# A change to a kernel

A Trainium2 kernel in Tile for eight cores. Each change is traced through the code before it is run; then its result is given, and at the end why.

## The inputs

The reference program's inputs, by name, type and shape, before any split over the cores:

~~~text
x: bfloat16 [4, 64, 64, 256]
L0_conv_in_w: bfloat16 [256, 256]
L0_conv_in_b: bfloat16 [256]
L0_conv_out_w: bfloat16 [256, 256]
L0_conv_out_b: bfloat16 [256]
L0_conv_off_w: bfloat16 [256, 144]
L0_conv_off_b: bfloat16 [144]
L0_conv_mask_w: bfloat16 [256, 72]
L0_conv_mask_b: bfloat16 [72]
L0_conv_dw_k: bfloat16 [256, 1, 3, 3]
L0_conv_bn_g: bfloat16 [256]
L0_conv_bn_b: bfloat16 [256]
L0_conv_bn_m: bfloat16 [256]
L0_conv_bn_v: bfloat16 [256]
L1_attn_Wt: bfloat16 [256, 32]
L1_attn_Wx: bfloat16 [32, 256]
L1_attn_bh: bfloat16 [32]
L1_attn_Wa: bfloat16 [32, 1]
L1_attn_ba: bfloat16 [1]
L1_ffn_attention_mask: bfloat16 [8, 1, 1, 4096]
L1_ffn_wr: bfloat16 [256, 1]
L1_ffn_br: bfloat16 [1]
L1_ffn_w1: bfloat16 [256, 1024]
L1_ffn_b1: bfloat16 [1024]
L1_ffn_w2: bfloat16 [1024, 256]
L1_ffn_b2: bfloat16 [256]
~~~

## The kernel

This version passes the check below. Parts that the changes do not touch are left out, as marked.

~~~python
# ... lines 1 to 3 stand in the diff
from concourse.kernels.custom_comms.mesh import tile_mesh_allgather_device
from concourse.kernels.custom_comms.operand import DstId, remote_transfer
from concourse.kernels.custom_comms.subchip_allgather import plan as plan_pairs
from concourse.libnrt import PhysicalAddress
F32 = mybir.dt.float32
BF = mybir.dt.bfloat16
AF = mybir.ActivationFunctionType
ALU = mybir.AluOpType
AX = mybir.AxisListType
PSUM = bass.MemoryType.PSUM
CORES = [list(range(8))]
def input_shard_spec():
    return {"x": (("core_a", "core_b"), None, None, None)}
def _sign_tables():
    sg = np.zeros((32, 4, 128), np.float32)
    for t, parts in enumerate((((0, 7, 0),), ((7, 7, 0),), ((14, 6, 0), (20, 6, 64)), ((26, 6, 0), (26, 6, 64)))):
        for u0, m, r0 in parts:
            for r in range(1 << m):
                for i in range(m):
                    sg[u0 + i, t, r0 + r] = 1.0 if (r >> i) & 1 else -1.0
    return sg
SQUARES = "PDPDPDDDPPPPDAAPDPPDPPDPDPDPPPPPDPDPDPDD"
def plan(squares, nch=8, yb=10, qb=4, ab=8, pb=5):
    ndu, rows, g_at, inf = 8, 16, 20, 1e9
# ... lines 28 to 33 left out
    free = dict(PE=0.0, ACT=0.0, DVE=0.0, POOL=0.0)
    dbank, nbank = [0.0] * 3, [0.0] * 3
    h = dict.fromkeys(("D", "RS", "A", "P", "N", "M", "T", "C", "EV", "X", "AV", "AP", "GM", "GE", "F"), 0)
    fsteps = (("PE", 0.3), ("DVE", 2.4), ("ACT", 0.3), ("DVE", 1.2), ("PE", 0.5), ("DVE", 0.5), ("PE", 0.3), ("DVE", 1.0))
    end, held, out, exp_set = {}, {}, [], False
    E = lambda *t: end.get(t, inf)
    while True:
# ... lines 41 to 61 left out
        if f < nch * 8:
            eng, d = fsteps[f % 8]
# ... lines 64 to 66 left out
            if not (f % 8 == 2 and exp_set):
                c.append((eng, r, -1, d, ("F", f)))
# ... lines 69 to 76 left out
        if u < nch * rows:
            r = E("C", 10 * (u // 2) + (4, 9)[u % 2])
            if u // 2 >= ab:
                r = max(r, E("X", u // 2 - ab))
            c.append(("ACT", r, 1, 0.478, ("EV", u)))
        j = h["X"]
        if j < nch * ndu and E("EV", j // ndu * rows + rows - 1) < inf:
# ... lines 84 to 96 left out
        for k, eng, d in (("T", "DVE", 0.6), ("A", "ACT", 0.947), ("P", "POOL", 2.15)):
            s = sq["D" if k == "T" else k]
            if h[k] < len(s):
                p = s[h[k]]
                c.append((eng, E("M", 2 * p + 1) if k == "T" else E("RS", 2 * p + 1), 0 if k != "A" else 2, d, (k, p)))
# ... lines 102 to 106 left out
        st, _, eng, d, t = min(c)
        k, i = t
        if k in ("X", "GE") and not exp_set:
            exp_set = True
            st += 1.283
        free[eng] = st + d
        fin = end[t] = st + d + lat
        out.append((st, t))
# ... lines 115 to 137 left out
def kernel(tc, ins, outs):
# ... lines 139 to 141 left out
    V = nc.vector
    bf = lambda a: np.ascontiguousarray(a).astype(ml_dtypes.bfloat16)
    pid = nc.partition_id()
    half = pid % 2
    partner = (pid // 2) * 2 + (1 - half)
# ... lines 147 to 167 left out
    with tc.tile_pool(name="const", bufs=1) as cp:
        ident = cp.tile([128, 128], BF, name="ident")
        identf = cp.tile([128, 128], F32, name="identf")
        edge_t = cp.tile([128, 4], F32, name="edge_t")
        row0 = cp.tile([128, 128], BF, name="row0")
        ones_f = cp.tile([128, 128], F32, name="ones_f")
        eps5 = cp.tile([128, 1], F32, name="eps5")
        t_sb = cp.tile([128, 16, 256], F32, name="t_sb")
        V.memset(row0[:], 0.0)
        V.memset(row0[0:1, :], 1.0)
        V.memset(ones_f[:], 1.0)
        V.memset(eps5[:], 1e-5)
        f = attn_prepare(tc, ins, locals(), cp)
        conv_phase(tc, ins, locals(), f)
        attn_ffn(tc, ins, out, locals(), f)
def conv_phase(tc, ins, e, f):
    nc = tc.nc
    V = nc.vector
    G = nc.gpsimd
    act = nc.scalar.activation
    mm = nc.tensor.matmul
# ... lines 189 to 197 stand in the diff
                    eng = nc.sync if h == 0 else nc.scalar
                    src = x[0, bass.ds(base + h * 16 + q * 8, 8), :, :].rearrange("y x c -> x y c")
# ... lines 200 to 225 stand in the diff
        for kk in range(2):
            src = ins["L0_conv_out_w"][:].rearrange("(g c) o -> c g o", c=32)[kk * 16 : kk * 16 + 16]
            G.dma_start(outw[:, kk, :], src)
# ... lines 229 to 263 stand in the diff
            first = True
            for ti, tt in enumerate((xo, xt)):
                for y in range(16):
                    for k in range(2):
                        last = ti == 1 and y == 15 and k == 1
                        ch = tt[:, y, k * 128 : k * 128 + 128]
                        mm(gram[:, k, :], ch, ch, start=first, stop=last, skip_group_check=True)
                        mm(sums[:, k : k + 1], ch, onec[:], start=first, stop=last, skip_group_check=True)
                        first = False
                if ti == 0:
# ... lines 274 to 281 stand in the diff
            mm(gs[:].rearrange("p a b -> p (a b)"), bdt[:], st[:].rearrange("p a b -> p (a b)"), start=True, stop=True)
# ... lines 283 to 298 stand in the diff
                for h in range(2):
                    for k in range(2):
                        dst = xnT[:, k, 2 + h * 16 + yb * 8 : 2 + h * 16 + yb * 8 + 8, 2:66]
                        if k == 0:
                            act(dst, tps[k][yb][:, :, h, :], AF.Identity, bias=sc[:, k, 1:2], scale=sc[:, k, 0:1])
                        else:
                            V.tensor_scalar(dst, tps[k][yb][:, :, h, :], sc[:, k, 0:1], sc[:, k, 1:2], ALU.mult, ALU.add)
                if yb == 0:
# ... lines 307 to 316 stand in the diff
                G.tensor_copy(omw[:, k, xy], offw[:, k].rearrange("p (g k t) -> p t k g", g=8, t=2)[:, xy])
            G.tensor_copy(omw[:, k, 2], mskw[:, k].rearrange("p (g k) -> p k g", g=8))
        for xy in range(2):
            G.tensor_copy(omb[0:1, xy], rows[:, 0:144].rearrange("p (g k t) -> p t k g", g=8, t=2)[:, xy])
# ... lines 321 to 332 stand in the diff
                    for t in range(9):
# ... lines 334 to 340 stand in the diff
                    y = yp * 2 + yy
                    for k in range(2):
                        mm(ops[:, yy, :], x1T[:, k, y].rearrange("p h x -> p (h x)"), omw[:, k].rearrange("p a b g -> p (a b g)"), start=(k == 0 and yy == 0), stop=False, skip_group_check=True)
                    mm(ops[:, yy, :], row0[:], omb[:].rearrange("p a b g -> p (a b g)"), start=False, stop=True, skip_group_check=True)
                act(OM[:, yp * 2 : yp * 2 + 2].rearrange("p y a b -> p y (a b)"), ops[:], AF.Copy)
# ... lines 346 to 358 stand in the diff
                o2, ml = OM[:, ys, 0:2, :], OM[:, ys, 2, :]
                mx = pw.tile([128, 8, 8], F32, name="mx")
                me = pw.tile(S3, F32, name="me")
                kg = lambda a: a.rearrange("p y (k g) -> p y g k", g=8)
                k9 = lambda a: a.rearrange("p y (k g) -> p y k g", g=8)
                bc = lambda a: a[:].unsqueeze(2).to_broadcast([128, 8, 9, 8])
                V.tensor_reduce(mx[:], kg(ml), AX.X, ALU.max)
                V.tensor_tensor(k9(me[:]), k9(ml), bc(mx), ALU.subtract)
                act(me[:], me[:], AF.Exp)
                hat = pw.tile([128, 3, 8, 2, 72], BF, name="hat")
                ab = pw.tile([128, 8, 2, 72], F32, name="ab")
                act(ab[:], o2, AF.Abs)
                act(hat[:, 0], o2, AF.Relu, scale=-1.0)
                act(hat[:, 2], o2, AF.Relu)
                act(hat[:, 1], ab[:], AF.Identity, scale=-1.0, bias=1.0)
                V.tensor_reduce(mx[:], kg(me[:]), AX.X, ALU.add)
# ... lines 375 to 388 stand in the diff
                        V.tensor_tensor(wv, wv, p_[:, ey].rearrange("p y (a q) -> p a y q", a=3), ALU.add)
                for i, d in enumerate((1, 3, 0, 4)):
                    s = d - 2
                    for h in range(2):
                        a, n = h * 64 + max(0, s), 64 - abs(s)
                        eng = (nc.sync, nc.scalar)[h]
                        eng.dma_start(Wsh[a : a + n, d, ys], W[a - s : a - s + n, d, ys])
            for rc in (0, 2):
                dwconv(rc)
            for yp in range(4):
                offsets(yp)
            for rc in (1, 3):
# ... lines 401 to 424 stand in the diff
                def accumulate(d, tf):
                    for j in range(4):
# ... lines 427 to 454 stand in the diff
                                mm(ops2[:, y2, :], ztb[:, y, k, :], outw[:, k, :], start=(k == 0 and y2 == 0), stop=False, skip_group_check=True)
# ... lines 456 to 462 stand in the diff
        for arm in tc.SwitchCoreId([mybir.EngineType.Pool], n=4 * 128):
            me = plan_pairs(2, arm.node_id_4 & 1)[arm.pa.phys]
            (w,) = [w for w in me.writes if w.dst != arm.pa.phys]
            pa = PhysicalAddress.from_phys(w.dst)
            cc.remote_dma_fused([remote_transfer(dst_ids=[DstId(rid=pa.rid, pnc=pa.pnc)], dma_engine_mask=w.engines, remote_sem=cc.sems[0].sem, src=src, dst=dst)])
        cc.wait_inc(cc.sems[0], 8, acquire=[dst])
        cc.wait_inc(cc.sems[1], passed.remote_sem_inc(), acquire=[dst])
def attn_prepare(tc, ins, e, po):
    nc = tc.nc
    V = nc.vector
    act = nc.scalar.activation
    mm = nc.tensor.matmul
    ident, eps5, t_sb = (e[k] for k in ("ident", "eps5", "t_sb"))
    KV = po.tile([128, 2, 2560], BF, name="KV")
    KVP = po.tile([128, 2, 2560], BF, name="KVP")
    qhl = po.tile([128, 2, 512], BF, name="qhl")
    sgt = po.tile([128, 4, 128], BF, name="sgt")
    wq = po.tile([128, 2, 64], BF, name="wq")
    wk = po.tile([128, 2, 64], BF, name="wk")
# ... lines 482 to 487 stand in the diff
            nc.sync.dma_start(sgt[i * 64 : i * 64 + 64].rearrange("p a b -> p (a b)"), e["d_sg"][:])
        wt = pool.tile([128, 2, 32], BF, name="wt", bufs=1)
        nc.sync.dma_start(wt[:], ins["L1_attn_Wt"][:].rearrange("(k p) u -> p k u", p=128))
        wx = pool.tile([32, 256], BF, name="wx", bufs=1)
        nc.sync.dma_start(wx[:], ins["L1_attn_Wx"][:])
        bh = pool.tile([128, 1], BF, name="bh", bufs=1)
        for i in range(4):
            nc.sync.dma_start(bh[i * 32 : i * 32 + 32, :], ins["L1_attn_bh"][:].unsqueeze(1))
        nc.sync.dma_start(wa[:], ins["L1_attn_Wa"][:])
# ... lines 497 to 511 stand in the diff
        for i in range(4):
            V.bn_stats(st[:, i, :], t_sb[:, c * 4 + i, :])
# ... lines 514 to 534 stand in the diff
                mm(dst[r, :], w_[:, k, :], lnT[:, k, :], start=k == 0, stop=k == 1, skip_group_check=True)
        if c % 2 == 1:
            hi = KV[:, hh, 2048:2560]
            act(hi, keep["k"][:], AF.Copy)
            for o in (32, 96):
                V.tensor_tensor(hi[o : o + 32], keep["k"][o : o + 32], hi[o : o + 32], ALU.subtract)
            pair_send(tc, KVP[:, hh, :], KV[:, hh, :])
            hi = qhl[:, hh, :]
# ... lines 543 to 555 stand in the diff
        wr = pb.tile([128, 2], BF, name="wr")
        nc.sync.dma_start(wr[:], ins["L1_ffn_wr"][:].rearrange("(k p) o -> p (k o)", p=128))
        br = pb.tile([128, 1], BF, name="br")
        nc.sync.dma_start(br[:], ins["L1_ffn_br"][:].unsqueeze(0).to_broadcast([128, 1]))
        brf = pb.tile([128, 1], F32, name="brf")
        V.tensor_copy(brf[:], br[:])
        b1 = pb.tile([128, 8], BF, name="b1")
        nc.sync.dma_start(b1[:], ins["L1_ffn_b1"][:].rearrange("(k p) -> p k", p=128))
        b1f = pb.tile([128, 8], F32, name="b1f")
        V.tensor_copy(b1f[:], b1[:])
        b2 = pb.tile([128, 256], BF, name="b2")
# ... lines 567 to 588 stand in the diff
    nc = tc.nc
    V = nc.vector
    act = nc.scalar.activation
    mm = nc.tensor.matmul
    G = nc.gpsimd
    ident, ones_f, eps5, t_sb = (e[k] for k in ("ident", "ones_f", "eps5", "t_sb"))
    KV, KVP, Fq, FqN, Fk, sgt, lnT2, wsb, wr, brf = (f[k] for k in ("KV", "KVP", "Fq", "FqN", "Fk", "sgt", "lnT2", "wsb", "wr", "brf"))
    yb, qb, ab, pb = 10, 4, 8, 5
    order = plan(SQUARES, 8, yb, qb, ab, pb)[0]
    mode = lambda p: SQUARES[p % len(SQUARES)]
    dual = lambda p: p % 5 in (1, 2, 4)
    with (
        tc.tile_pool(name="py", bufs=yb) as py,
        tc.tile_pool(name="pq", bufs=qb) as pq,
        tc.tile_pool(name="pA", bufs=ab) as pA,
        tc.tile_pool(name="pP", bufs=pb) as pP,
        tc.tile_pool(name="pacc", bufs=2) as pacc,
        tc.tile_pool(name="pln", bufs=1) as pln,
        tc.tile_pool(name="psD", bufs=3, space=PSUM) as psD,
        tc.tile_pool(name="psN", bufs=3, space=PSUM) as psN,
        tc.tile_pool(name="psA", bufs=1, space=PSUM) as psA,
        tc.manual_schedule(engines={mybir.EngineType.PE, mybir.EngineType.Activation, mybir.EngineType.DVE, mybir.EngineType.Pool}),
    ):
        T = {}
# ... lines 613 to 616 left out
        def product(kind, pool, rhs, i):
            p = i // 2
            c, r = p // 40, p % 5
            todo = [i, i + 1] if dual(p) else [i]
            tiles = [pool.tile([128, 512], F32, name=kind) for _ in todo]
            for k, tl in zip(todo, tiles):
                T[(kind, k)] = tl
            for j in range(2):
                for k, tl in zip(todo, tiles):
                    h = k % 2
                    kp = (p // 5 % 8) * 2 + ((0, 0, h, 1, 1)[r])
                    hk, b = kp // 8, (kp % 8) * 2 + j
                    t = (h, 2, 3, h, 2)[r]
                    rows = slice(h * 64, h * 64 + 64) if dual(p) else slice(0, 128)
                    mm(tl[:, j * 256 : j * 256 + 256], Fk[hk][rows, t, b * 128 : b * 128 + 128], rhs[rows, t, c * 256 : c * 256 + 256], start=j == 0, stop=j == 1, skip_group_check=True)
        def finish(c, s):
            qs = slice(c * 2, c * 2 + 2)
            if s == 0:
                den = T["den"] = psN.tile([128, 512], F32, name="N")
                acc = T[("acc", c)]
                for q in range(2):
                    for n in range(4):
                        mm(den[:, q : q + 1], acc[:, n // 2, (n % 2) * 256 + q * 128 : (n % 2) * 256 + q * 128 + 128], ones_f[:, 0:1], start=(q == 0 and n == 0), stop=n == 3, skip_group_check=True)
            elif s == 1:
                rd = pln.tile([128, 2], F32, name="rd")
                V.reciprocal(rd[:], T["den"][:, 0:2])
                st = pln.tile([128, 2, 6], F32, name="st")
                mv = T["mv"] = pln.tile([128, 2, 2], F32, name="mv")
                for q in range(2):
                    V.scalar_tensor_tensor(t_sb[:, c * 2 + q, :], T[("av", c)][:, q, :], rd[:, q : q + 1], t_sb[:, c * 2 + q, :], ALU.mult, ALU.add)
                for q in range(2):
                    V.bn_stats(st[:, q, :], t_sb[:, c * 2 + q, :])
                for q in range(2):
                    V.bn_aggr(mv[:, q, :], st[:, q, :])
            elif s == 2:
                rs = T["rs"] = pln.tile([128, 2], F32, name="rs")
                act(rs[:], T["mv"][:, :, 1], AF.Abs_reciprocal_sqrt, bias=eps5[:])
            elif s == 3:
                mv, rs = T["mv"], T["rs"]
                nw = pln.tile([128, 2], F32, name="nw")
                V.tensor_tensor(nw[:], rs[:], rs[:], ALU.mult)
                V.scalar_tensor_tensor(nw[:], mv[:, :, 1], eps5[:], nw[:], ALU.add, ALU.mult)
                V.tensor_scalar(nw[:], nw[:], -0.5, 1.5, ALU.mult, ALU.add)
                V.tensor_tensor(rs[:], rs[:], nw[:], ALU.mult)
                l2 = T["l2"] = pln.tile([128, 2, 256], BF, name="l2")
                for q in range(2):
                    V.tensor_scalar(l2[:, q, :], t_sb[:, c * 2 + q, :], mv[:, q, 0:1], rs[:, q : q + 1], ALU.subtract, ALU.mult)
            elif s == 4:
                tp = T["tp"] = psN.tile([128, 4, 128], BF, name="N")
                for q in range(2):
                    for k in range(2):
                        nc.tensor.transpose(tp[:, k * 2 + q, :], T["l2"][:, q, k * 128 : k * 128 + 128], ident[:])
            elif s == 5:
                V.tensor_copy(lnT2[:, :, qs, :].rearrange("p k q t -> p k (q t)"), T["tp"][:].rearrange("p (k q) t -> p k (q t)", k=2))
            elif s == 6:
                wp = T["wp"] = psN.tile([128, 2], F32, name="N")
                for q in range(2):
                    for k in range(2):
                        mm(wp[:, q : q + 1], lnT2[:, k, c * 2 + q, :], wr[:, k : k + 1], start=(q == 0 and k == 0), stop=k == 1, skip_group_check=True)
            else:
                V.tensor_scalar(wsb[:, qs], T["wp"][:], brf[:], None, ALU.add)
                V.tensor_tensor(t_sb[:, qs, :], t_sb[:, qs, :], T["l2"][:], ALU.add)
        for k, i in order:
            p = i // 2
            if k == "D":
                product("D", psD, Fq, i)
            elif k == "N":
                product("N", psN, FqN, i)
# ... lines 685 to 689 left out
            elif k == "P":
                G.tensor_tensor(T[("y", i)][:], T[("y", i)][:], T[("y", i)][:], ALU.mult)
            elif k == "M":
                Q = fetch("Q", p, pq, [128, 2, 512], BF)
                V.tensor_tensor(Q[:, i % 2, :], T.pop(("N", i))[:], T[("y", p)][:, i % 2, :], ALU.mult)
            elif k == "T":
                V.tensor_tensor(T[("Q", i)][:], T[("Q", i)][:], T[("y", i)][:], ALU.mult)
            elif k == "C":
                al = fetch("al", i // 5, psA, [128, 512], F32)
                mm(al[:], ident[:], T[("Q", p)][:, i % 2, :], start=i % 5 == 0, stop=i % 5 == 4)
            elif k == "EV":
                A = fetch("A", p, pA, [128, 2, 512], F32)
                act(A[:, i % 2, :], T.pop(("al", i))[:], AF.Copy)
            elif k == "X":
                P = fetch("P", i, pP, [128, 2, 512], BF)
                act(P[:], T.pop(("A", i))[:], AF.Exp)
            elif k == "AP":
                acc = fetch("acc", i // 8, pacc, [128, 2, 512], F32)
                if i % 8 == 0:
                    G.tensor_copy(acc[:], T[("P", i)][:])
                else:
                    G.tensor_tensor(acc[:], acc[:], T[("P", i)][:], ALU.add)
            elif k == "AV":
                av = fetch("av", i // 8, psA, [128, 2, 256], F32)
                for n in range(4):
                    kp = (i % 8) * 2 + n // 2
                    b = (kp % 8) * 2 + n % 2
                    vv = (KV, KVP)[kp // 8][:, b // 8, (b % 8) * 256 : (b % 8) * 256 + 256]
                    for q in range(2):
                        o = (n % 2) * 256 + q * 128
                        mm(av[:, q, :], T[("P", i)][:, n // 2, o : o + 128], vv, start=(i % 8 == 0 and n == 0 and q == 0), stop=(i % 8 == 7 and n == 3), skip_group_check=True)
            elif k == "GM":
                D = T[("G", i)] = psD.tile([128, 512], F32, name="D")
                r = slice((i % 2) * 64, (i % 2) * 64 + 64)
                mm(D[:], sgt[r, i // 4, :], KVP[r, i % 4 // 2, 2048:2560], start=True, stop=True)
            elif k == "GE":
                act(Fk[1][:, i // 4, (i % 4) * 512 : (i % 4) * 512 + 512], T.pop(("G", i))[:], AF.Exp)
            elif k == "F":
                finish(i // 8, i % 8)
def ffn(tc, ins, out, e, f):
    nc = tc.nc
    V = nc.vector
    act = nc.scalar.activation
    mm = nc.tensor.matmul
    t_sb, ones_f, row0, identf, pid = (e[k] for k in ("t_sb", "ones_f", "row0", "identf", "pid"))
    lnT2, wsb, b1f, b2 = (f[k] for k in ("lnT2", "wsb", "b1f", "b2"))
    J = 31
    with tc.tile_pool(name="pf", bufs=1) as pf, tc.tile_pool(name="pg", bufs=2) as pg, tc.tile_pool(name="ps6", bufs=2, space=PSUM) as ps6:
        w1 = pf.tile([128, 2, 1024], BF, name="w1")
        nc.scalar.dma_start(w1[:], ins["L1_ffn_w1"][:].rearrange("(k p) o -> p k o", p=128))
        w2 = pf.tile([128, 8, 256], BF, name="w2")
        nc.scalar.dma_start(w2[:], ins["L1_ffn_w2"][:].rearrange("(k p) o -> p k o", p=128))
# ... lines 742 to 748 left out
        for c in range(4):
            for hc in range(8):
                hp = ps6.tile([128, 512], F32, name="hp")
                for k in range(2):
                    mm(hp[:], w1[:, k, hc * 128 : hc * 128 + 128], lnT2[:, k, c * 4 : c * 4 + 4, :].rearrange("p y t -> p (y t)"), start=k == 0, stop=k == 1)
                act(hT[:, hc, c * 512 : c * 512 + 512], hp[:], AF.Gelu_apprx_tanh, bias=b1f[:, hc : hc + 1])
# ... lines 755 to 759 left out
        V.tensor_scalar(mm2[:, 1:2], mm2[:, 1:2], -1.0, None, ALU.mult)
        tr = ps6.tile([2, 128], F32, name="sp")
        nc.tensor.transpose(tr[:], mm2[:], identf[:])
        ex = pf.tile([2, 1], F32, name="ex")
        V.tensor_reduce(ex[:], tr[:], AX.X, ALU.max)
        d2 = pf.tile([2, 2], F32, name="d2")
        V.tensor_scalar(d2[:], identf[0:2, 0:2], ex[:], None, ALU.mult)
        bb = ps6.tile([128, 2], F32, name="sp")
        mm(bb[:], ones_f[0:2, :], d2[:], start=True, stop=True)
# ... lines 769 to 772 left out
        V.tensor_tensor(rng[:], tmp1[:, 0:1], tmp1[:, 1:2], ALU.add)
        V.tensor_scalar(lo[:], tmp1[:, 1:2], -1.0, None, ALU.mult)
        for it in range(6):
            V.tensor_scalar(rng[:], rng[:], 1.0 / 32, None, ALU.mult)
            thr = pg.tile([128, J], F32, name="thr")
            V.tensor_scalar(thr[:], jt[:], rng[:], lo[:], ALU.mult, ALU.add)
            cmp = pg.tile([128, J, 32], F32, name="cmp")
            V.tensor_tensor(cmp[:], wall[:].unsqueeze(1).to_broadcast([128, J, 32]), thr[:].unsqueeze(2).to_broadcast([128, J, 32]), ALU.is_gt)
            cnt = pg.tile([128, J], F32, name="cnt")
            V.tensor_reduce(cnt[:], cmp[:], AX.X, ALU.add)
# ... lines 783 to 793 left out
        for c in range(4):
# ... lines 795 to 802 left out
            for r in range(8):
                for h in range(2):
                    row = (r % 2) * 32 + h * 16 + c * 4
                    dst = out[r // 2, row : row + 4, :, :].rearrange("y x c -> x y c")
                    eng = nc.sync if h == 0 else nc.scalar
                    eng.dma_start(dst, og[c][h * 64 : h * 64 + 64, r, :].rearrange("p (y c) -> p y c", y=4))
~~~

## The check

Each version is built for the chip and then run in the instruction-level simulator with its race detector on. The run must end, and the outputs must be finite and agree with the reference within bounds. A version can fail by a data race, a semaphore race, a deadlock, NaN or inf, wrong values, a read of memory that it has not written, or a refusal by the build. The simulator fills memory that was never written with NaN and refuses most reads of bytes that still belong to an earlier tile. Tile gives a tile its slot at its first write; tiles of one tag take their slots in the order in which the code first writes them, while other ready work may be reordered; a deadlock over slots is found when the kernel is built.

## Change 1, to the kernel above

~~~diff
--- before.py
+++ after.py
@@ -1,3 +1,4 @@
+from contextlib import ExitStack
 import numpy as np
 import ml_dtypes
 from concourse import bass, mybir
@@ -189,9 +190,13 @@
     half, pid = e["half"], e["pid"]
     ident, identf, row0, edge_t, eps5, t_sb = (e[k] for k in ("ident", "identf", "row0", "edge_t", "eps5", "t_sb"))
     x = ins["x"]
-    with tc.tile_pool(name="pa", bufs=1) as pa:
+    with ExitStack() as stack:
+        pa = stack.enter_context(tc.tile_pool(name="pa", bufs=1))
+        pw = stack.enter_context(tc.tile_pool(name="pw", bufs=1))
+        inner = stack.enter_context(ExitStack())
+        pi = inner.enter_context(tc.tile_pool(name="pi", bufs=1))
         xo = pa.tile([128, 16, 256], BF, name="xo")
-        xt = pa.tile([128, 16, 256], BF, name="xt")
+        xt = pi.tile([128, 16, 256], BF, name="xt")
         for tt, base in ((xo, half * 32), (xt, 32 - half * 32)):
             for q in range(2):
                 for h in range(2):
@@ -200,26 +205,26 @@
                     eng.dma_start(tt[h * 64 : h * 64 + 64, q * 8 : q * 8 + 8, :], src)
         nc.scalar.dma_start(ident[:], e["d_id"][:])
         nc.scalar.dma_start(identf[:], e["d_idf"][:])
-        bdt = pa.tile([128, 128], F32, name="bdt")
+        bdt = pi.tile([128, 128], F32, name="bdt")
         nc.scalar.dma_start(bdt[:], e["d_bd"][:])
         shift = pa.tile([128, 5, 128], BF, name="shift")
         nc.sync.dma_start(shift[:].rearrange("p d q -> p (d q)"), e["d_shift"][:])
-        bnp = pa.tile([128, 4, 2], BF, name="bnp")
-        dwk = pa.tile([128, 2, 9], BF, name="dwk")
+        bnp = pi.tile([128, 4, 2], BF, name="bnp")
+        dwk = pi.tile([128, 2, 9], BF, name="dwk")
         for i, nm in enumerate(("v", "g", "m", "b")):
             G.dma_start(bnp[:, i, :], ins["L0_conv_bn_" + nm][:].rearrange("(k p) -> p k", p=128))
             if i == 0:
                 G.dma_start(dwk[:], ins["L0_conv_dw_k"][:].rearrange("(k p) a h w -> p k (a h w)", p=128))
         G.dma_start(edge_t[:], e["d_edge"][bass.ds(pid, 1), :, :].rearrange("a p c -> (a p) c"))
-        inw = pa.tile([128, 2, 256], BF, name="inw")
+        inw = pi.tile([128, 2, 256], BF, name="inw")
         G.dma_start(inw[:], ins["L0_conv_in_w"][:].rearrange("(k p) o -> p k o", p=128))
-        inb = pa.tile([128, 256], BF, name="inb")
-        G.dma_start(inb[:], ins["L0_conv_in_b"][:].unsqueeze(0).to_broadcast([128, 256]))
-        offw = pa.tile([128, 2, 144], BF, name="offw")
+        inb = pi.tile([1, 256], BF, name="inb")
+        G.dma_start(inb[:], ins["L0_conv_in_b"][:].unsqueeze(0))
+        offw = pi.tile([128, 2, 144], BF, name="offw")
         G.dma_start(offw[:], ins["L0_conv_off_w"][:].rearrange("(k p) o -> p k o", p=128))
-        mskw = pa.tile([128, 2, 72], BF, name="mskw")
+        mskw = pi.tile([128, 2, 72], BF, name="mskw")
         G.dma_start(mskw[:], ins["L0_conv_mask_w"][:].rearrange("(k p) o -> p k o", p=128))
-        rows = pa.tile([1, 216], BF, name="rows")
+        rows = pi.tile([1, 216], BF, name="rows")
         G.dma_start(rows[:, 0:144], ins["L0_conv_off_b"][:].unsqueeze(0))
         G.dma_start(rows[:, 144:216], ins["L0_conv_mask_b"][:].unsqueeze(0))
         outw = pa.tile([128, 2, 256], BF, name="outw")
@@ -229,35 +234,33 @@
         outb = pa.tile([128, 256], BF, name="outb")
         G.memset(outb[:], 0.0)
         G.dma_start(outb[0:1, :], ins["L0_conv_out_b"][:].unsqueeze(0))
-        xnT = pa.tile([128, 2, 36, 68], BF, name="xnT")
+        xnT = pi.tile([128, 2, 36, 68], BF, name="xnT")
         for sl in (xnT[:, :, :, 0:2], xnT[:, :, :, 66:68]):
             V.memset(sl, 0.0)
-        x1T = pa.tile([128, 2, 16, 2, 64], BF, name="x1T")
+        x1T = pi.tile([128, 2, 16, 2, 64], BF, name="x1T")
         W = pa.tile([128, 5, 16, 5, 8], BF, name="W")
         Wsh = pa.tile([128, 5, 16, 5, 8], BF, name="Wsh")
         G.memset(W[:], 0.0)
         G.memset(Wsh[:], 0.0)
-        bns = pa.tile([128, 2], F32, name="bns")
-        bnb = pa.tile([128, 2], F32, name="bnb")
+        bns = pi.tile([128, 2], F32, name="bns")
+        bnb = pi.tile([128, 2], F32, name="bnb")
         act(bns[:], bnp[:, 0, :], AF.Sqrt, bias=eps5[:])
         V.reciprocal(bns[:], bns[:])
         V.tensor_tensor(bns[:], bns[:], bnp[:, 1, :], ALU.mult)
         V.tensor_tensor(bnb[:], bns[:], bnp[:, 2, :], ALU.mult)
         V.tensor_tensor(bnb[:], bnp[:, 3, :], bnb[:], ALU.subtract)
-        ksc = pa.tile([128, 2, 9], F32, name="ksc")
+        ksc = pi.tile([128, 2, 9], F32, name="ksc")
         V.tensor_tensor(ksc[:], dwk[:], bns[:].unsqueeze(2).to_broadcast([128, 2, 9]), ALU.mult)
-        diag = pa.tile([128, 2, 9, 128], BF, name="diag")
+        diag = pi.tile([128, 2, 9, 128], BF, name="diag")
         for k in range(2):
             for t in range(9):
                 V.tensor_scalar(diag[:, k, t, :], ident[:], ksc[:, k, t : t + 1], None, ALU.mult)
-        with tc.tile_pool(name="pst", bufs=1, space=PSUM) as pst:
-            f["setup"](pst, pa)
-        sc = pa.tile([128, 2, 2], F32, name="sc")
+        sc = pi.tile([128, 2, 2], F32, name="sc")
         with tc.tile_pool(name="ps0", bufs=1, space=PSUM) as ps0:
             gram = ps0.tile([128, 2, 128], F32, name="gram")
             sums = ps0.tile([128, 2], F32, name="sums")
             gs = ps0.tile([128, 2, 2], F32, name="gs")
-            onec = pa.tile([128, 1], BF, name="onec")
+            onec = pi.tile([128, 1], BF, name="onec")
             V.memset(onec[:], 1.0)
             tps = [[ps0.tile([128, 8, 2, 64], BF, name=f"tp{k}{yb}") for yb in range(2)] for k in range(2)]
             tqs = ps0.tile([128, 2, 4, 2, 64], BF, name="tqs")
@@ -274,8 +277,8 @@
                     for y in range(16):
                         for k in range(2):
                             nc.tensor.transpose(tps[k][y // 8][:, y % 8].rearrange("p h x -> p (h x)"), xo[:, y, k * 128 : k * 128 + 128], ident[:])
-            st = pa.tile([128, 2, 2], F32, name="st")
-            junk = pa.tile([128, 128], F32, name="junk")
+            st = pi.tile([128, 2, 2], F32, name="st")
+            junk = pi.tile([128, 128], F32, name="junk")
             for k in range(2):
                 V.tensor_copy(st[:, k, 0:1], sums[:, k : k + 1])
                 V.scalar_tensor_tensor(junk[:], gram[:, k, :], 1.0, identf[:], ALU.mult, ALU.mult, accum_out=st[:, k, 1:2])
@@ -283,16 +286,16 @@
             for k in range(2):
                 for i, y in enumerate((14, 15, 0, 1)):
                     nc.tensor.transpose(tqs[:, k, i].rearrange("p h x -> p (h x)"), xt[:, y, k * 128 : k * 128 + 128], ident[:])
-            gsb = pa.tile([128, 2, 2], F32, name="gsb")
+            gsb = pi.tile([128, 2, 2], F32, name="gsb")
             V.tensor_copy(gsb[:], gs[:])
-            var = pa.tile([128, 2], F32, name="var")
+            var = pi.tile([128, 2], F32, name="var")
             V.tensor_tensor(var[:], gsb[:, :, 0], gsb[:, :, 0], ALU.mult)
             V.tensor_tensor(var[:], gsb[:, :, 1], var[:], ALU.subtract)
             V.tensor_scalar(var[:], var[:], 0.0, None, ALU.max)
             act(var[:], var[:], AF.Sqrt, bias=eps5[:])
             V.reciprocal(sc[:, :, 0], var[:])
             V.scalar_tensor_tensor(sc[:, :, 1], gsb[:, :, 0], -1.0, sc[:, :, 0], ALU.mult, ALU.mult)
-            sct = pa.tile([128, 2, 2, 2], F32, name="sct")
+            sct = pi.tile([128, 2, 2, 2], F32, name="sct")
             for i in range(2):
                 V.tensor_scalar(sct[:, i], sc[:], edge_t[:, i : i + 1], None, ALU.mult)
             for yb in range(2):
@@ -307,10 +310,16 @@
                     for k in range(2):
                         act(xnT[:, k, 0:2, 2:66], tqs[:, k, 0:2, 1, :], AF.Identity, bias=sct[:, 0, k, 1:2], scale=sct[:, 0, k, 0:1])
                         V.tensor_scalar(xnT[:, k, 34:36, 2:66], tqs[:, k, 2:4, 0, :], sct[:, 1, k, 0:1], sct[:, 1, k, 1:2], ALU.mult, ALU.add)
-        omw = pa.tile([128, 2, 3, 9, 8], BF, name="omw")
-        omb = pa.tile([128, 3, 9, 8], BF, name="omb")
-        inwp = pa.tile([128, 2, 32, 8], BF, name="inwp")
-        bias = pa.tile([128, 3, 32, 8], F32, name="bias")
+        with tc.tile_pool(name="pst", bufs=1, space=PSUM) as pst:
+            f["setup"](pst, pi)
+        omw = pi.tile([128, 2, 3, 9, 8], BF, name="omw")
+        omb = pi.tile([128, 3, 9, 8], BF, name="omb")
+        inwp = pi.tile([128, 2, 32, 8], BF, name="inwp")
+        inbp = pi.tile([128, 32, 8], BF, name="inbp")
+        G.memset(inbp[:], 0.0)
+        rowe = pi.tile([128, 2, 128], BF, name="rowe")
+        for i in range(2):
+            G.tensor_scalar(rowe[:, i], row0[:], edge_t[:, i : i + 1], None, ALU.mult)
         G.memset(omb[:], 0.0)
         for k in range(2):
             for xy in range(2):
@@ -321,12 +330,11 @@
         G.tensor_copy(omb[0:1, 2], rows[:, 144:216].rearrange("p (g k) -> p k g", g=8))
         for k in range(2):
             G.tensor_copy(inwp[:, k].rearrange("p c g -> p g c"), inw[:, k].rearrange("p (g c) -> p g c", g=8))
-        G.tensor_copy(bias[:, 1].rearrange("p c g -> p g c"), inb[:].rearrange("p (g c) -> p g c", g=8))
-        for i in (0, 2):
-            G.tensor_scalar(bias[:, i], bias[:, 1], edge_t[:, 2 + i // 2 : 3 + i // 2], None, ALU.mult)
+        G.tensor_copy(inbp[0:1].rearrange("p c g -> p g c"), inb[:].rearrange("p (g c) -> p g c", g=8))
         OM = pa.tile([128, 16, 3, 72], F32, name="OM")
         xp = pa.tile([128, 20, 32, 8], BF, name="xp")
-        with tc.tile_pool(name="ps2", bufs=2, space=PSUM) as ps2, tc.tile_pool(name="pw", bufs=1) as pw:
+        ps2 = inner.enter_context(tc.tile_pool(name="ps2", bufs=2, space=PSUM))
+        if True:
             def dwconv(rc):
                 for k in range(2):
                     cps = ps2.tile([128, 8, 64], F32, name="cps")
@@ -334,7 +342,7 @@
                         dy, dx = t // 3 - 1, t % 3 - 1
                         mm(cps[:], diag[:, k, t, :], xnT[:, k, rc * 8 + 2 + dy : rc * 8 + 10 + dy, 2 + dx : 66 + dx], start=t == 0, stop=t == 8)
                     y0 = (rc % 2) * 8
-                    act(x1T[:, k, y0 : y0 + 8, rc // 2, :], cps[:], AF.Silu, bias=bnb[:, k : k + 1])
+                    e["silu"] = act(x1T[:, k, y0 : y0 + 8, rc // 2, :], cps[:], AF.Silu, bias=bnb[:, k : k + 1])
             def offsets(yp):
                 ops = ps2.tile([128, 2, 216], F32, name="ops")
                 for yy in range(2):
@@ -346,13 +354,16 @@
             def project(rb):
                 xpp = ps2.tile([128, 4, 256], F32, name="xpp")
                 for r4 in range(4):
-                    for k in range(2):
+                    r = rb * 4 + r4
+                    for k in range(3):
                         for h in range(2):
-                            mm(xpp[h * 64 : h * 64 + 64, r4, :], xnT[:, k, rb * 4 + r4 + 16 * h, 2:66], inwp[:, k].rearrange("p c g -> p (c g)"), start=(k == 0 and r4 % 2 == 0), stop=k == 1, skip_group_check=True)
-                for r2 in range(2):
-                    b = {0: 0, 9: 2}.get(rb * 2 + r2, 1)
-                    rr = rb * 4 + r2 * 2
-                    V.tensor_tensor(xp[:, rr : rr + 2].rearrange("p r c g -> p r (c g)"), xpp[:, r2 * 2 : r2 * 2 + 2, :], bias[:, b].rearrange("p c g -> p (c g)").unsqueeze(1).to_broadcast([128, 2, 256]), ALU.add)
+                            o_ = xpp[h * 64 : h * 64 + 64, r4, :]
+                            if k < 2:
+                                mm(o_, xnT[:, k, r + 16 * h, 2:66], inwp[:, k].rearrange("p c g -> p (c g)"), start=(k == 0 and r4 % 2 == 0), stop=False, skip_group_check=True)
+                            else:
+                                one = rowe[:, 0] if h == 0 and r < 2 else rowe[:, 1] if h == 1 and r >= 18 else row0[:]
+                                mm(o_, one[:, 0:64], inbp[:].rearrange("p c g -> p (c g)"), start=False, stop=True, skip_group_check=True)
+                act(xp[:, rb * 4 : rb * 4 + 4].rearrange("p r c g -> p (r c g)"), xpp[:].rearrange("p r c -> p (r c)"), AF.Copy)
             def weights(yh):
                 ys = slice(yh * 8, yh * 8 + 8)
                 S3 = [128, 8, 72]
@@ -375,14 +386,14 @@
                 V.reciprocal(mx[:], mx[:])
                 V.tensor_tensor(k9(me[:]), k9(me[:]), bc(mx), ALU.mult)
                 far = pw.tile(S3, F32, name="far")
-                V.tensor_tensor(far[:], ab[:, :, 0, :], ab[:, :, 1, :], ALU.max)
+                G.tensor_tensor(far[:], ab[:, :, 0, :], ab[:, :, 1, :], ALU.max)
                 mb = pw.tile(S3, BF, name="mb")
                 V.scalar_tensor_tensor(mb[:], far[:], 1.0, me[:], ALU.is_lt, ALU.mult)
                 A = pw.tile([128, 3, 8, 72], BF, name="A")
                 for ey in range(3):
                     V.tensor_tensor(A[:, ey], mb[:], hat[:, ey, :, 1, :], ALU.mult)
                 for ex in range(3):
-                    p_ = pw.tile([128, 3, 8, 72], BF, name=f"p{ex}")
+                    p_ = pw.tile([128, 3, 8, 72], BF, name=f"p{ex % 2}")
                     V.tensor_tensor(p_[:], A[:], hat[:, ex, :, 0, :].unsqueeze(1).to_broadcast([128, 3, 8, 72]), ALU.mult)
                     for ey in range(3):
                         wv = W[:, ex : ex + 3, ys, ey : ey + 3, :].rearrange("p a y b g -> p a y (b g)")
@@ -401,24 +412,23 @@
                 dwconv(rc)
             for yp in range(4, 8):
                 offsets(yp)
-            for rb in range(3):
+            weights(0)
+            for rb in range(5):
                 project(rb)
-            weights(0)
-            for rb in range(3, 5):
-                project(rb)
-            weights(1)
+            pre = nc.scalar.preload_act_table_set("natural_log_exp_and_others")
+            tc.add_manual_dep(pre.ins, e["silu"].ins.name, mybir.DependencyInfo(mybir.DependencyClass.NoSync, mybir.DependencyReason.DATA), reason="table order")
+            inner.close()
         with (
-            tc.tile_pool(name="pt", bufs=6) as pt,
+            tc.tile_pool(name="pt", bufs=4) as pt,
             tc.tile_pool(name="pz", bufs=2) as pz,
             tc.tile_pool(name="ps4", bufs=1, space=PSUM) as ps4,
-            tc.tile_pool(name="ps6", bufs=2, space=PSUM) as ps6,
         ):
             for yh in range(2):
                 ys = slice(yh * 8, yh * 8 + 8)
                 zps = [ps4.tile([128, 512], F32, name=f"zps{j}") for j in range(4)]
                 count = [0]
                 def product(eng, d, dy):
-                    tmp = pt.tile([128, 8, 32, 8], BF, name="tmp" if eng is V else "tmpg", bufs=6 if eng is V else 3)
+                    tmp = pt.tile([128, 8, 32, 8], BF, name="tmp" if eng is V else "tmpg", bufs=4 if eng is V else 2)
                     w_ = (W if d == 2 else Wsh)[:, d, ys, dy, :].unsqueeze(2).to_broadcast([128, 8, 32, 8])
                     eng.tensor_tensor(tmp[:], xp[:, yh * 8 + dy : yh * 8 + dy + 8], w_, ALU.mult)
                     return d, tmp[:].rearrange("p y c g -> p (y c g)")
@@ -427,28 +437,39 @@
                         mm(zps[j][:], shift[:, d, :], tf[:, j * 512 : j * 512 + 512], start=count[0] == 0, stop=count[0] == 24)
                     count[0] += 1
                 taps = [(d, dy) for d in (2, 1, 3, 0, 4) for dy in range(5)]
-                pool_taps = [(2, 3), (2, 4), (1, 4), (3, 4), (0, 4)]
+                pool_taps = [(2, 3), (2, 4), (1, 4), (3, 4), (0, 4), (4, 4)]
                 rest = [t for t in taps if t not in pool_taps]
                 slow = None
                 for i, t in enumerate(rest):
-                    if i % 4 == 0:
+                    if i % 3 == 0 and i < 18:
                         if slow is not None:
                             accumulate(*slow)
-                        slow = product(G, *pool_taps[i // 4])
+                        slow = product(G, *pool_taps[i // 3])
                     accumulate(*product(V, *t))
+                    if yh == 0 and i == 9:
+                        with tc.issue_after(pre.ins):
+                            weights(1)
                 accumulate(*slow)
-                zb = pz.tile([128, 8, 256], BF, name="zb")
+                zb = pz.tile([128, 8, 256], BF, name="zb", bufs=1)
                 for j in range(4):
-                    (act(zb[:, j * 2 : j * 2 + 2].rearrange("p y c -> p (y c)"), zps[j][:], AF.Copy))
+                    dst = zb[:, j * 2 : j * 2 + 2].rearrange("p y c -> p (y c)")
+                    if yh == 1 and j % 2 == 1:
+                        V.tensor_copy(dst, zps[j][:])
+                    else:
+                        act(dst, zps[j][:], AF.Copy)
                 for yq in range(2):
-                    zt = ps6.tile([128, 4, 2, 128], BF, name="zt", bufs=1)
+                    spare = yh == 1 and yq == 1
+                    zt = ps4.tile([128, 4, 2, 128], BF, name="zps0" if spare else "zt")
                     for y in range(4):
                         for k in range(2):
                             nc.tensor.transpose(zt[:, y, k, :], zb[:, yq * 4 + y, k * 128 : k * 128 + 128], ident[:])
                     ztb = pz.tile([128, 4, 2, 128], BF, name="ztb")
-                    act(ztb[:].rearrange("p y k c -> p (y k c)"), zt[:].rearrange("p y k c -> p (y k c)"), AF.Copy)
+                    if spare:
+                        V.tensor_copy(ztb[:].rearrange("p y k c -> p (y k c)"), zt[:].rearrange("p y k c -> p (y k c)"))
+                    else:
+                        act(ztb[:].rearrange("p y k c -> p (y k c)"), zt[:].rearrange("p y k c -> p (y k c)"), AF.Copy)
                     for yy in range(2):
-                        ops2 = ps6.tile([128, 2, 256], F32, name="ops2", bufs=1)
+                        ops2 = ps4.tile([128, 2, 256], F32, name=f"zps{1 + yy}" if spare else "ops2")
                         for y2 in range(2):
                             y = yy * 2 + y2
                             for k in range(2):
@@ -456,7 +477,8 @@
                             mm(ops2[:, y2, :], row0[:], outb[:], start=False, stop=True, skip_group_check=True)
                         ya = yh * 8 + yq * 4 + yy * 2
                         V.tensor_tensor(t_sb[:, ya : ya + 2, :], ops2[:], xo[:, ya : ya + 2, :], ALU.add)
-                    f["tokens"](ps6, pz, yh * 2 + yq)
+                    f["tokens"](ps4, pz, yh * 2 + yq, "zps3" if spare else "zt")
+                f["features"](ps4, yh, ("kps", "qps") if yh == 0 else ("kps", "qps", "zt", "ops2"))
 def pair_send(tc, dst, src):
     with tc.collective(replica_groups=CORES, shared_outs=[dst], sems=2) as cc:
         passed = cc.remote_sem_update_broadcast(cc.sems[1]).ins
@@ -482,6 +504,8 @@
     bhf = po.tile([128, 1], F32, name="bhf")
     wa = po.tile([32, 1], BF, name="wa")
     coef = po.tile([128, 4], F32, name="coef")
+    Fk0 = po.tile([128, 4, 2048], BF, name="Fk0")
+    Fq = po.tile([128, 4, 2048], BF, name="Fq")
     keep = {}
     def setup(ps, pool):
         for i in range(2):
@@ -497,15 +521,15 @@
         V.tensor_copy(bhf[:], bh[:])
         for i in range(2):
             V.tensor_copy(wq[:, :, i * 32 : i * 32 + 32], wt[:])
-            wxp = ps.tile([128, 32], BF, name="zt", bufs=1)
+            wxp = ps.tile([128, 32], BF, name="wxp")
             nc.tensor.transpose(wxp[:], wx[:, i * 128 : i * 128 + 128], ident[0:32, 0:32])
             for j in range(2):
                 V.tensor_copy(wk[:, i, j * 32 : j * 32 + 32], wxp[:])
-        cps = ps.tile([128, 4], F32, name="zt", bufs=1)
+        cps = ps.tile([128, 4], F32, name="cps")
         for g in range(4):
             mm(cps[:, g : g + 1], sgt[0:32, g, :], wa[:], start=g == 0, stop=g == 3, skip_group_check=True)
         V.tensor_copy(coef[:], cps[:])
-    def tokens(ps, pool, c):
+    def tokens(ps, pool, c, tag):
         hh = c // 2
         st = pool.tile([128, 4, 6], F32, name="st")
         mv = pool.tile([128, 4, 2], F32, name="mv")
@@ -514,21 +538,24 @@
             V.bn_aggr(mv[:, i, :], st[:, i, :])
         rs = pool.tile([128, 4], F32, name="rs")
         nb = pool.tile([128, 4], F32, name="nb")
-        act(rs[:], mv[:, :, 1], AF.Sqrt, bias=eps5[:])
-        V.reciprocal(rs[:], rs[:])
+        act(rs[:], mv[:, :, 1], AF.Ln, bias=eps5[:])
+        act(rs[:], rs[:], AF.Exp, scale=-0.5)
         V.scalar_tensor_tensor(nb[:], mv[:, :, 0], -1.0, rs[:], ALU.mult, ALU.mult)
         kv = KV[:, hh, (c % 2) * 1024 : (c % 2) * 1024 + 1024].rearrange("p (y c) -> p y c", y=4)
         for i in range(4):
-            act(kv[:, i, :], t_sb[:, c * 4 + i, :], AF.Identity, bias=nb[:, i : i + 1], scale=rs[:, i : i + 1])
-        tp = ps.tile([128, 2, 4, 128], BF, name="zt", bufs=1)
+            if hh == 1 and i % 2 == 1:
+                V.tensor_scalar(kv[:, i, :], t_sb[:, c * 4 + i, :], rs[:, i : i + 1], nb[:, i : i + 1], ALU.mult, ALU.add)
+            else:
+                act(kv[:, i, :], t_sb[:, c * 4 + i, :], AF.Identity, bias=nb[:, i : i + 1], scale=rs[:, i : i + 1])
+        tp = ps.tile([128, 2, 4, 128], BF, name=tag)
         for y in range(4):
             for k in range(2):
                 nc.tensor.transpose(tp[:, k, y, :], kv[:, y, k * 128 : k * 128 + 128], ident[:])
         lnT = pool.tile([128, 2, 512], BF, name="lnT")
         act(lnT[:].rearrange("p k t -> p (k t)"), tp[:].rearrange("p k y t -> p (k y t)"), AF.Copy)
         if c % 2 == 0:
-            keep["k"] = ps.tile([128, 512], F32, name="kps", bufs=1)
-            keep["q"] = ps.tile([128, 512], F32, name="qps", bufs=1)
+            keep["k"] = ps.tile([128, 512], F32, name="kps")
+            keep["q"] = ps.tile([128, 512], F32, name="qps")
         r = slice((c % 2) * 64, (c % 2) * 64 + 64)
         for w_, dst in ((wk, keep["k"]), (wq, keep["q"])):
             for k in range(2):
@@ -543,13 +570,24 @@
             act(hi, keep["q"][:], AF.Identity, bias=bhf[:])
             for o in (32, 96):
                 V.scalar_tensor_tensor(hi[o : o + 32], keep["q"][o : o + 32], bhf[o : o + 32], hi[o : o + 32], ALU.add, ALU.subtract)
-    return dict(KV=KV, KVP=KVP, qhl=qhl, sgt=sgt, coef=coef, setup=setup, tokens=tokens)
+    def features(ps, hh, tags):
+        n = 0
+        for dst in (Fk0, Fq):
+            for c in (hh * 2, hh * 2 + 1):
+                r = slice((c % 2) * 64, (c % 2) * 64 + 64)
+                src = qhl[r, hh, :] if dst is Fq else KV[r, hh, 2048:2560]
+                for t in range(4):
+                    fp = ps.tile([128, 512], F32, name=tags[n % len(tags)])
+                    n += 1
+                    mm(fp[:], sgt[r, t, :], src, start=True, stop=True)
+                    act(dst[:, t, c * 512 : c * 512 + 512], fp[:], AF.Exp)
+    return dict(Fk0=Fk0, Fq=Fq, features=features, KV=KV, KVP=KVP, qhl=qhl, sgt=sgt, coef=coef, setup=setup, tokens=tokens)
 def attn_ffn(tc, ins, out, e, f):
     nc = tc.nc
     V = nc.vector
     act = nc.scalar.activation
     mm = nc.tensor.matmul
-    KV, KVP, qhl, sgt, coef = (f[k] for k in ("KV", "KVP", "qhl", "sgt", "coef"))
+    KV, KVP, sgt, coef, Fk0, Fq = (f[k] for k in ("KV", "KVP", "sgt", "coef", "Fk0", "Fq"))
     with tc.tile_pool(name="pb", bufs=1) as pb:
         lnT2 = pb.tile([128, 2, 16, 128], BF, name="lnT2")
         wsb = pb.tile([128, 16], F32, name="wsb")
@@ -567,22 +605,12 @@
         V.memset(b2[:], 0.0)
         nc.sync.dma_start(b2[0:1, :], ins["L1_ffn_b2"][:].unsqueeze(0))
         with tc.tile_pool(name="pc", bufs=1) as pc:
-            Fq = pc.tile([128, 4, 2048], BF, name="Fq")
             FqN = pc.tile([128, 4, 2048], BF, name="FqN")
-            Fk = [pc.tile([128, 4, 2048], BF, name=f"Fk{i}") for i in range(2)]
-            with tc.tile_pool(name="ps5", bufs=4, space=PSUM) as ps5:
-                for half in range(2):
-                    for dst in (Fk[0], Fq):
-                        for t in range(4):
-                            for c in (half * 2, half * 2 + 1):
-                                sl = slice(c * 512, c * 512 + 512)
-                                r = slice((c % 2) * 64, (c % 2) * 64 + 64)
-                                src = qhl[r, c // 2, :] if dst is Fq else KV[r, c // 2, 2048:2560]
-                                fp = ps5.tile([128, 512], F32, name="fp")
-                                mm(fp[:], sgt[r, t, :], src, start=True, stop=True)
-                                act(dst[:, t, sl], fp[:], AF.Exp)
-                                if dst is Fq:
-                                    V.tensor_scalar(FqN[:, t, sl], Fq[:, t, sl], coef[:, t : t + 1], None, ALU.mult)
+            Fk = [Fk0, pc.tile([128, 4, 2048], BF, name="Fk1")]
+            for c in range(4):
+                sl = slice(c * 512, c * 512 + 512)
+                for t in range(4):
+                    (V if c == 0 else nc.gpsimd).tensor_scalar(FqN[:, t, sl], Fq[:, t, sl], coef[:, t : t + 1], None, ALU.mult)
             attention(tc, e, locals())
         ffn(tc, ins, out, e, locals())
 def attention(tc, e, f):
~~~

### Trace

1. The hunks, in order.
 - Import of `ExitStack`.
 - `conv_phase` pools: `pa`, `pw`, and an inner stack holding `pi`. Many tiles move from `pa` to `pi`; `inb` shrinks to `[1, 256]`.
 - `f["setup"]` moves behind `ps0`.
 - `bias` goes; `inbp` and `rowe` arrive. `ps2` joins the inner stack.
 - `dwconv` records `e["silu"]`.
 - `project` adds the bias by matmul and evacuates with one ACT copy.
 - `weights`: `far` on G, tags `p0`/`p1`.
 - Order: `weights(0)`, five `project`, a table preload, `inner.close()`. `weights(1)` moves into the tap loop.
 - Taps: six Pool taps, `tmp` 4 slots, `tmpg` 2. `ps6` folds into `ps4`; `spare` tiles reuse `zps0..3`.
 - `tokens` uses Ln and Exp, a tag argument, and some DVE normalisation. `features` is new; `Fk0` and `Fq` live in the const pool; `FqN` is made partly on GpSimd.

2. Pool nesting. Entry order is `pa`, `pw`, `inner`(`pi`, then `ps2`). `ps0` and `pst` open and close in between. `inner.close()` releases `ps2`, then `pi`; `pw` lies below and stays. Does anything read a `pi` tile later? The later code reads `xo`, `shift`, `outw`, `outb`, `W`, `Wsh`, `OM`, `xp` (all `pa`) and the `pw` tiles. The results of `setup` (`wq`, `wk`, `bhf`, `coef`) are `po` tiles. Nothing in `pi` is read after the close.

3. SBUF, bytes per partition. Const: 17984 for the early tiles including `t_sb`, 20480 for KV and KVP, 2048 `qhl`, 1024 `sgt`, about 608 for small ones, 32768 for `Fk0` and `Fq`: about 74912. `pa`: 8192+1280+1024+512+6400+6400+13824+10240 = 47872. `pw`: 256+2304+6912+4608+2304+1152+3456+6912 = 27904. `pi` is near 39 KB. Together these are about 190000, against roughly 208 KiB = 212992 usable by the Trainium skill's SBUF page. The tap phase has 150688 + `pt` 24576 + `pz` about 13 KB = 188000. In attention the four feature tiles total the same as before. `ffn` carries 32768 more, but `FqN`, `Fk1` and the attention pools are gone by then; its part lines are left out. No overflow is seen.

4. PSUM. `ps0`: gram, sums, gs, four `tp`, `tqs` = 8 banks. `pst`: `wxp`, `cps` = 2, after `ps0` has closed. `ps2`: `cps` 1, `ops` 1728 bytes 1, `xpp` 4096 bytes 2, times two = 8. `ps4`: `zps0..3`, `zt`, `ops2`, `kps`, `qps` = 8. Each reused tile is 2048 bytes or less, so tag sizes do not grow.

5. `project`, bias rows. Is `edge_t[:, i]` the right column when the old code used 2 and 3? `sct[:, i]` scales `xnT` rows 0:2 and 34:36 by columns 0 and 1, with channels on partitions, so those columns are the top and bottom edge factors. `rowe[:, i]` keeps partition 0 only. For rb=0, r=0,1, h=0 reads `xnT` rows 0,1 and takes `rowe[:, 0]`. For rb=4, r=18,19, h=1 reads rows 34,35 and takes `rowe[:, 1]`. For rb=2 all take `row0`. The old bias was per partition and covered both halves in one add, which explains its separate columns. The new selection matches the zeroing of `xnT`; the values of the table itself are left out.

6. `project`, flags. For r4=0, `start` clears one bank on the h quadrants; r4=1 has k=0 without start and overwrites on clear bits; k=1 and k=2 add. r4=2 is in the second bank and starts again. Halves 0:64 and 64:128 are separate quadrants, so h=1 does not clear h=0. `one[:, 0:64]` with `inbp` `[128, 256]` gives `[64, 256]`. `inbp` is memset on all partitions before row 0 is copied; rows 1..127 of both operands are zero, so no NaN enters. The ACT copy reads 1024 fp32 over two banks; the Trainium skill's advanced-details page permits multi-bank reads.

7. The preload. `e["silu"]` is last set by `dwconv(3)`, k=1, which precedes `pre`. The edge goes from `pre` to that instruction; the block's ACT instructions get an edge to `pre`. `pre` needs nothing from `weights(1)`, so no cycle forms. The set contains exp and ln; a later function outside it gets its own load, as the Trainium skill's ScalarE page describes a load before each activation that needs one. Whether the builder knows the method and set name cannot be seen; the name is one the ScalarE page lists.

8. `weights(1)` at yh=0, i=9. It writes `W[..., 8:16, ...]` and `Wsh` at the same rows; the products of yh=0 read rows 0:8. The reads of rows 8:16 start at yh=1, later in code, so Tile orders them. Could slots lock? `pw` has one slot a tag; the second `me` waits for readers of `weights(0)`, all earlier. With `p{ex % 2}`, ex=2 waits for ex=0's three adds, which come before it. `far` on G reads `ab`, SBUF, so no PSUM operand. On Pool, `far` follows the slow product of tap 3, which needs only a `tmpg` slot freed by an earlier accumulate. No wait circle exists.

9. Taps. `rest` has 25-6 = 19 entries. i = 0,3,...,15 make six Pool products; i=18 is blocked by `i < 18`. Accumulates: 19 + 5 inside + 1 after = 25, so `count[0] == 24` stops on the last. Live `tmpg` is at most one, plus one being made, against two slots.

10. `ps4` reuse at yh=1, yq=1. `zps0` is reborn as `zt` after all four `zps` were copied to `zb`; `ops2` goes to `zps1`, `zps2`; `tokens(3)` uses `zps3`. Each tag's first writes follow code order, and each waits on a reader already traced. The DVE and ACT evacuations touch different banks. `kps`, `qps` are allocated at c=0 and c=2, filled by halves at c and c+1, read by `hi` and the subtract, then reused by `features`. Is `keep["k"]` read after that? Not until c=2 makes a new tile. This closes.

11. `tokens`. `Ln(var + eps)` then `Exp(-0.5 * .)` gives the reciprocal root; var + 1e-5 is positive. The DVE form `t*rs + nb` equals the ACT form. `rs` and `nb` are both fp32 scalars, as the one-dtype rule wants.

12. `features`. For hh=0, c=0,1; r is the 64-row half; `src` matches the old `qhl[r, c // 2]` and `KV[r, c // 2, 2048:2560]`. It runs after odd `tokens`, which writes both. 2 x 2 x 4 tiles per hh, so all 2048 columns of `Fk0` and `Fq` are written. `pair_send` only reads KV.

13. `FqN`. Every c, t pair is covered, c=0 on DVE and 1..3 on GpSimd, SBUF only, with an fp32 `coef` pointer. `attention` takes `Fq`, `FqN`, `Fk` from `locals()`, where all exist. `coef` comes from `setup`, run earlier.

14. Weighing. No certain fault was found. The riskiest new access is the reuse of `zps0..3` by the last quarter, closed by the copies to `zb` that precede it in code; next comes the preload call and its manual edge, closed as far as printed lines go by the acyclic order silu, `pre`, `weights(1)`. Residual risk lies in builder behaviour over these edges. The forecast is a pass.

Verdict before the run: it passes the check (chance of passing: 84 in 100).

### Result

The version was refused by the build.

~~~text
AssertionError: tensor_tensor on nc.gpsimd: max with in0 dt.float32, in1 dt.float32 and out dt.float32 has no Pool-engine datapath: with a floating-point out the Pool engine runs only pow, or add, subtract and mult on floating-point inputs (neuron-cc: NCC_IBIR766 "the Pool engine only supports pow/add/subtract/mult for float TensorTensor", or NCC_IXCG966 / NCC_IXCG083 when in0 is a 32- or 64-bit integer); use nc.vector.tensor_tensor
~~~

## Trying a fix

The message refuses a `tensor_tensor` on `nc.gpsimd` with `max`, in0, in1 and out all float32: with a floating-point out the Pool engine runs only pow, add, subtract and mult. The line is in `weights`: `G.tensor_tensor(far[:], ab[:, :, 0, :], ab[:, :, 1, :], ALU.max)`, where `far` and `ab` are F32 tiles. The change set it off by turning `V` into `G`; step 8 of the trace asked only whether an operand lay in PSUM. A repair can supply the elementwise maximum on an engine that has it. The maximum is kept, because `ALU.is_lt` on `far` masks points with either offset of 1.0 or more, and the engine goes back to `V`, as the message advises. The other printed `G.tensor_tensor` calls use mult or add, and the `tensor_scalar` calls moved to Pool use mult, so none repeats the slip.

~~~diff
--- before.py
+++ after.py
@@ -387,5 +387,5 @@
                 V.tensor_tensor(k9(me[:]), k9(me[:]), bc(mx), ALU.mult)
                 far = pw.tile(S3, F32, name="far")
-                G.tensor_tensor(far[:], ab[:, :, 0, :], ab[:, :, 1, :], ALU.max)
+                V.tensor_tensor(far[:], ab[:, :, 0, :], ab[:, :, 1, :], ALU.max)
                 mb = pw.tile(S3, BF, name="mb")
                 V.scalar_tensor_tensor(mb[:], far[:], 1.0, me[:], ALU.is_lt, ALU.mult)
~~~

The maximum runs on the Vector engine again, as in the version that passed, so this refusal goes. No tile, slot or byte count changes, and both inputs start at partition 0. The refusal came while the kernel was being built, so a later fault may still be hidden: the preload with its manual edge, `issue_after`, the reused `zps` tags, or the space total. The trace found none of these at fault, which leaves a pass likely. Chance of passing: 80 in 100.

The patched version passed the check.

The run confirms that moving `far` back to `V` cures the fault, and the rest of the change passes with it, though no hunk was tested alone and the patched version was not run on a chip. The patch gives up only the Pool placement of that maximum; the printed code shows no second place to mend. The try says that step 8 "asked only whether an operand lay in PSUM"; it also traced the slots.

## Why change 1 failed

The rule that decides the case comes from the build's message: on Pool, a `tensor_tensor` with a floating-point output has a fixed list of operations, and the maximum is outside it. Before change 1 the line stood on `V`, which kept it clear of that list. The GPSIMD page of the Trainium skill also gives "Elementwise add/mul/max on a tile" to VectorE, with speed as the ground; the message makes this maximum a refusal.

On a chip. The build refuses this version, so no program exists and nothing reaches a chip.

The trace in hindsight. Step 8 missed the fault: "`far` on G reads `ab`, SBUF, so no PSUM operand" is true, but the step tested only memory space, slots and waits and did not ask whether Pool runs `ALU.max` on fp32. Step 1 had listed "`far` on G" without its operation. The printed code gave a hint: elsewhere the passing kernel's `G.tensor_tensor` calls use `ALU.mult` and `ALU.add`, the tap products among them, while `ALU.max` stood on `V`. That hint proves nothing by itself; the operation still had to be checked against what Pool supports.

Step 14's "No certain fault was found" and its forecast of a pass fell with it, and its ranking put the `zps` reuse and the preload first. The patched version keeps both and passes.

Step 6 justified the two-bank ACT read, and step 13 accepted the `FqN` products on Pool (`tensor_scalar` with `ALU.mult`); both remain in the patched version.

To carry over. When a change moves a `tensor_tensor` from `nc.vector` to `nc.gpsimd`, check the ALU operation together with the dtypes as well as the memory: a floating-point output on Pool is limited to pow, or add, subtract and mult on floating-point inputs, so `max` is refused.
